# A change to a kernel

A Trainium2 kernel in raw Bass. Each change is traced through the code before it is run; then its result is given, and at the end why.

## The inputs

The reference program's inputs, by name, type and shape:

~~~text
x: float32 [32, 128, 256]
ctx_1024: float32 [32, 128, 256]
L0_attn_past_kv: float32 [16, 16, 16]
L0_attn_W_qkv: float32 [256, 768]
L0_attn_gn_weight: float32 [16]
L0_attn_gn_bias: float32 [16]
L0_xattn_Wq: float32 [256, 256]
L0_xattn_Wk: float32 [256, 256]
L0_xattn_Wv: float32 [256, 256]
L0_xattn_Wo: float32 [256, 256]
L0_xattn_bo: float32 [256]
L0_ffn_router_w: float32 [8, 256]
L0_ffn_w_fc: float32 [8, 256, 1024]
L0_ffn_b_fc: float32 [8, 1024]
L0_ffn_w_proj: float32 [8, 1024, 256]
L0_ffn_b_proj: float32 [8, 256]
~~~

## The kernel

This version passes the check below. Parts that the changes do not touch are left out, as marked.

~~~python
import concourse.bass as bass
from concourse import mybir
from contextlib import ExitStack
import numpy as np
B, T, C = 32, 128, 256
N_TOK = B * T
NH, HD = 16, 16
E, H = 8, 1024
P = 128
NCH = C // P
TW = 32
NT = P // TW
PAIR = TW // HD
HPT = NCH * PAIR
HC = H // P
SLOT = 256
HALVES = SLOT // P
ROW = C + 2
CAP = N_TOK + SLOT
EPS = 1e-5
SCALE = 1.0 / float(np.sqrt(HD))
CROSS = float(NH * HD)
# ... lines 23 to 30 stand in the diff
    def __init__(self, loop, k):
        self.n = ROUND * loop + k
        self.r = k % ROUND
        self.g = loop + k // ROUND
        self.fixed = isinstance(loop, int)
    def exists(self):
        return not self.fixed or 0 <= self.n < B
class Chain:
    def __init__(self, eng, sem, base):
        self.eng, self.sem, self.base, self.k = eng, sem, base, 0
    def link(self, ins, then=None):
        ins.then_inc(self.sem, 1)
        self.k += 1
        self.eng.wait_ge(self.sem, self.base + self.k)
        if then:
            then(self.eng)
def decoder_kernel(nc, x, ctx_in, kv_blocks, w_qkv, gn_scale, gn_shift, wq_t, wk_t, wv_t, wo_t, bo,
                   router_t, w_fc, b_fc, w_proj, b_proj, decay_c, small_c, bits_c, out):
# ... lines 49 to 51 left out
    ds = bass.ds
    ctx = ExitStack()
    with ctx:
# ... lines 55 to 59 left out
        def sem(name):
            return ctx.enter_context(nc.semaphore(name))
        sent = nc.dram_tensor("sent_rows", [E, CAP, ROW], f32, kind="Internal").ap()
        sent_flat = sent.rearrange("e r c -> (e r) c")
        total = nc.dram_tensor("residual_sum", [N_TOK + SLOT, C], f32, kind="Internal").ap()
        small = sb("small", [P, 2 * P + 32])
        bits = sb("bits", [P, BITS], bf16)
# ... lines 67 to 73 left out
        tab_i = sb("tab_i", [1, 4, E], i32)
# ... lines 75 to 78 left out
        decay = ab("decay", [P, NT, HPT * T])
        ident, stat_w = small[:, 0:P], small[:, P:2 * P]
        eps_c, minus_one, one_c, t_c = (small[:, 2 * P + i:2 * P + i + 1] for i in range(4))
        slot_neg = [small[:, 2 * P + 4 + i:2 * P + 5 + i] for i in range(HPT)]
        region = small[:, 2 * P + 8:2 * P + 16]
        lanes8 = small[:, 2 * P + 16:2 * P + 24]
        lane = small[:, 2 * P + 24:2 * P + 25]
        half_neg = small[:, 2 * P + 25:2 * P + 29]
        own_head = [small[:, 2 * P + 29 + j:2 * P + 30 + j] for j in range(PAIR)]
        pad_row = small_c[:, 2 * P + 32:2 * P + 32 + HALVES * ROW].rearrange("p (h c) -> p h c", h=HALVES)
        before_b, ones_b = bits[:, 0:P], bits[:, P:2 * P]
        rows_t = [bits[:, (2 + b) * P:(3 + b) * P] for b in range(NT)]
        rows_s = [bits[:, (6 + b) * P:(7 + b) * P] for b in range(NT)]
        above, below = bits[:, 10 * P:10 * P + TW], bits[:, 10 * P + TW:10 * P + 2 * TW]
        wqk_s = ab("wqk_s", [P, NCH, 2 * C])
        wvr_s = ab("wvr_s", [P, NCH, C])
        wva_s = ab("wva_s", [P, NCH, C])
        wq_s = ab("wq_s", [P, NCH, C])
        wk_s = ab("wk_s", [P, NCH, C])
        wo_s = ab("wo_s", [P, NCH, C])
        bo_s = ab("bo_s", [P, C])
        rt_s = ab("rt_s", [P, NCH, E])
        kvb = ab("kvb", [P, NCH, P])
        gnw = ab("gnw", [P, C])
        gnb = ab("gnb", [P, C])
# ... lines 104 to 114 left out
        bits_f = staging[:, 0:BITS]
        kvb_raw = staging[:, 3 * 512:3 * 512 + C].rearrange("p (k n) -> p k n", k=NCH)
# ... lines 117 to 167 left out
        h_f = [sb(f"h_f{i}", [P, SLOT]) for i in range(2)]
        h_hi = [sb(f"h_hi{i}", [P, SLOT], f32r) for i in range(4)]
        h_lo = [sb(f"h_lo{i}", [P, SLOT], f32r) for i in range(4)]
        xs_hi = sb("xs_hi", [P, NCH, SLOT], f32r)
        xs_lo = sb("xs_lo", [P, NCH, SLOT], f32r)
        y_b = sb("y_b", [P, HALVES, C])
        y_w = sb("y_w", [P, HALVES, C])
        NLAST = N_TOK // (4 * P)
        last_in = [sb(f"last_in{i}", [P, 4, C]) for i in range(NLAST)]
        last_out = [sb(f"last_out{i}", [P, 4, C]) for i in range(NLAST)]
        last_nm = sb("last_nm", [P, NLAST, 4])
        last_rs = sb("last_rs", [P, NLAST, 4])
        last_st = sb("last_st", [P, NLAST, 4, 6])
        last_mv = sb("last_mv", [P, NLAST, 4, 2])
        last_ve = sb("last_ve", [P, NLAST, 4])
        bank = [ctx.enter_context(nc.psum_tensor(f"bank{i}", [P, 512], f32)) for i in range(8)]
        ps_s, (ps_prep, ps_y, bank_g, ps_f) = bank[0:NT], bank[NT:8]
        ps_g = bank_g[:, 0:C]
# ... lines 186 to 192 stand in the diff
            max_scores att_maxed max_T max_out att_scores att_exp att_done o_out o_turned
            rden_done att_norm att_back att_back_out att_proj
            ln2_chain ln2_var ln2_rstd x2_done x2_again x2_T x2_T_out logits lg_out
            top_chain gap_done gap_exp picked ranked rank_read put_chain placed share_chain shared
            tab_chain counts_ready tab_ready raw_split raw_hi w_ready chain_first
            rows_turned rows_in xs_chain xs_ready fc_done h_done h_chain h_split
            y_done y_chain y_biased y_weighted meta_ready last_chain last_var last_rstd_raw last_rstd last_act last_dve out_stored
            passed""".split()
        s = {k: sem(k) for k in names}
        s_load = [sem(f"loaded{i}") for i in range(4)]
        s_sent = [sem(f"sent{i}") for i in range(4)]
        s_total = [sem(f"total_stored{i}") for i in range(4)]
        s_pad = sem("pad_filled")
        s_wraw = sem("weights_loaded")
# ... lines 207 to 213 stand in the diff
            with eng.Fori(0, E // 2 - 1) as pair:
                for k in range(2):
                    body(2 * pair + k, k, True, True)
            body(E - 2, 0, True, False)
            body(E - 1, 1, False, False)
        def first(c, k):
            return c.fixed and c.n < k
# ... lines 221 to 228 stand in the diff
                for k in range(ROUND):
                    step(loop, k)
            for k in range(B - ROUND, B + DRAIN):
                step(0, k)
        def own_columns(v):
            head = v[:, 0, 0:HD]
            return bass.AP(head.tensor, head.offset,
# ... lines 236 to 247 stand in the diff
            def load(c):
                if not first(c, 4):
                    sp.wait_ge(s["xb_done"], c.n - 3)
                    apart(sp)
                    sp.wait_ge(s["prep_T"], c.n - 3)
                    apart(sp)
                sp.dma_start(x_t[c.r][:, :], x[ds(c.n, 1), :, :].rearrange("b t c -> (b t) c"))\
                    .then_inc(s_load[c.r], 16)
                sp.dma_start(c_t[c.r][:, :], ctx_in[ds(c.n, 1), :, :].rearrange("b t c -> (b t) c"))\
                    .then_inc(s_load[c.r], 16)
            def store_total(c):
                sp.wait_ge(s["x2_done"], c.n + 1)
                apart(sp)
# ... lines 261 to 283 stand in the diff
                             w_fc[ds(e, 1), :, :].rearrange("e (k p) n -> p (e k) n", p=P))\
                    .then_inc(s_wraw, 16)
                sp.dma_start(w_raw[:, NCH * H:WROW].rearrange("p (k n) -> p k n", k=HC),
                             w_proj[ds(e, 1), :, :].rearrange("e (k p) n -> p (e k) n", p=P))\
                    .then_inc(s_wraw, 16)
            def step(loop, k):
                if k >= 0:
                    run(load, At(loop, k + 3))
                run(store_total, At(loop, k - 3))
                if isinstance(loop, int) and k == LEAD - 1:
                    sp.dma_start(bfc_s[:, :, :], b_fc).then_inc(s["consts_expert"], 16)
                    sp.dma_start(bproj_s[:, :, :].rearrange("p e c -> p (e c)"),
                                 b_proj.rearrange("e c -> (e c)").partition_broadcast(P))\
                        .then_inc(s["consts_expert"], 16)
                    load_weights(0)
                if k == SPLIT + HC // SPLITS:
# ... lines 300 to 313 stand in the diff
                    apart(sp)
                    sp.dma_start(rows[:, :, :],
                                 sent[ds(e, 1), ds(j * SLOT, SLOT), :].rearrange("e (h p) c -> p (e h) c", p=P))\
                        .then_inc(s_rows, 16)
                if has_after:
                    sp.wait_ge(s["raw_split"], e + 2)
                    apart(sp)
                    load_weights(e + 2)
            experts(sp, expert)
            n_all = sp.value_load(tab_i[0:1, 3, 0:1], min_val=E, max_val=(2 * N_TOK) // SLOT + E)
            sp.wait_ge(s["rows_turned"], n_all + EVER)
            sp.wait_ge(s["meta_ready"], n_all + EVER)
            sp.dma_start(rows[:, :, :], sent[0, 0:SLOT, :].rearrange("(h p) c -> p h c", p=P)).then_inc(s_rows, 16)
            total_v = total[0:N_TOK, :].rearrange("(b p j) c -> b p j c", p=P, j=4)
            out_v = out.rearrange("b t c -> (b t) c").rearrange("(b p j) c -> b p j c", p=P, j=4)
            n_add = sp.value_load(tab_i[0:1, 3, 1:2], min_val=E, max_val=16 * ((2 * N_TOK) // SLOT + E))
            for half in range(HALVES):
                sp.wait_ge(s_added[half], n_add + 16 * EVER)
                apart(sp)
            for b in range(NLAST):
                sp.dma_start(last_in[b][:, :, :], total_v[b]).then_inc(s_last[b], 16)
            for b in range(NLAST):
                sp.wait_ge(s["last_act"], 3 * (b + 1))
                sp.wait_ge(s["last_dve"], b + 1)
                sp.dma_start(out_v[b], last_out[b][:, :, :]).then_inc(s["out_stored"], 16)
            sp.wait_ge(s["out_stored"], 16 * NLAST)
        @block.tensor
        def _(pe):
            mm, tr = nc.tensor.matmul, nc.tensor.transpose
            def tile(r):
# ... lines 344 to 349 stand in the diff
                    for k in range(NCH):
                        at = (i * NCH + k) * P
                        last = tr(ps_prep[:, at:at + P], src[:, k * P:(k + 1) * P], ident)
# ... lines 353 to 358 stand in the diff
                                  xcT[:, 0, k, :], start=(k == 0), stop=(k == NCH - 1))
# ... lines 360 to 365 stand in the diff
                                  xcT[:, 1, k, :], start=(k == 0), stop=(k == NCH - 1))
# ... lines 367 to 372 stand in the diff
                                  start=(k == 0), stop=(k == NCH - 1))
                last.then_inc(s["prep_v"], 1)
            def ret_scores(c):
                pe.wait_ge(s["qk_out"], c.n + 1)
                for k in range(NCH):
                    at = slice(k * PAIR * T, (k + 1) * PAIR * T)
                    for r in range(NT):
                        if k == 0 and not first(c, 1):
                            if first(c, 2):
                                pe.wait_ge(s["ret_decayed"], r + 1)
                            else:
                                pe.wait_ge(s["att_maxed"], 4 * (c.n - 2) + r + 1)
                        last = mm(ps_s[r][:, at], qkT[tile(r), 1, k, :],
                                  q_own[tile(r), k, :, :].rearrange("p j t -> p (j t)"),
                                  start=(k == 0), stop=(k == NCH - 1))
                        if k == NCH - 1:
                            last.then_inc(s["ret_scores"], 1)
# ... lines 390 to 395 stand in the diff
                    else:
                        pe.wait_ge(s["max_out"], c.n - 1)
                for k in range(NCH):
                    at = slice(k * T, (k + 1) * T)
                    for r in range(NT):
                        mm(ps_y[tile(r), at], kvb[:, k, tile(r)], qkT[:, 0, k, :], start=(k == 0), stop=False)
                    for j in range(PAIR):
                        for r in range(NT):
                            h = (k * NT + r) * PAIR + j
# ... lines 405 to 411 left out
            def y_back(c):
                if not first(c, 1):
                    pe.wait_ge(s["qx_out"], c.n)
                for k in range(NCH):
                    last = tr(ps_g[:, k * P:(k + 1) * P], y_raw[:, k * P:(k + 1) * P], ident)
                last.then_inc(s["y_back"], 1)
            def x1_turn(c):
                pe.wait_ge(s["x1_done"], c.n + 1)
                for k in range(NCH):
                    last = tr(ps_g[:, k * P:(k + 1) * P], x1[:, k * P:(k + 1) * P], ident)
# ... lines 422 to 427 stand in the diff
                                  start=(k == 0), stop=(k == NCH - 1))
                last.then_inc(s["qx"], 1)
            def columns(r, b):
# ... lines 431 to 436 stand in the diff
                        for r in range(NT):
                            if k == 0 and j == 0:
                                if first(c, 1):
                                    pe.wait_ge(s["ret_decayed"], 4 + r + 1)
                                else:
                                    pe.wait_ge(s["att_exp"], 4 * (c.n - 1) + r + 1)
                            mm(ps_s[r][:, at], qx_own[c.r % 2][tile(r), k, j, :], kxT[c.r][tile(r), k, :],
                               start=(k == 0 and j == 0), stop=False)
                for b in range(NT):
# ... lines 446 to 451 left out
            def max_turn(c):
                pe.wait_ge(s["att_maxed"], 4 * (c.n + 1))
                if first(c, 1):
# ... lines 455 to 458 left out
            def att_scores(c):
                for k in range(NCH):
                    at = slice(k * PAIR * T, (k + 1) * PAIR * T)
                    for r in range(NT):
                        if k == 0 and (not c.fixed or c.n + 2 < B):
# ... lines 464 to 475 left out
            def att_values(c):
                pe.wait_ge(s["att_exp"], 4 * (c.n + 1))
                if not c.fixed or c.n + 2 < B:
# ... lines 479 to 486 left out
            def o_turn(c):
                pe.wait_ge(s["o_out"], c.n + 1)
                if not first(c, 1):
# ... lines 490 to 499 left out
            def att_proj(c):
                pe.wait_ge(s["att_back_out"], c.n + 1)
                for k in range(NCH):
                    last = mm(ps_f[:, 0:C], attT[:, k, :], wo_s[:, k, :], start=(k == 0), stop=(k == NCH - 1))
                last.then_inc(s["att_proj"], 1)
            def x2_turn(c):
                pe.wait_ge(s["x2_done"], c.n + 1)
                if not first(c, 1):
# ... lines 508 to 511 left out
            def logits(c):
                pe.wait_ge(s["x2_T_out"], c.n + 1)
                for k in range(NCH):
                    last = mm(ps_f[:, 0:E], x2T[:, k, :], rt_s[:, k, :], start=(k == 0), stop=(k == NCH - 1))
                last.then_inc(s["logits"], 1)
            def rank(c):
                pe.wait_ge(s["picked"], c.n + 1)
                if not c.fixed or c.n + 1 < B:
# ... lines 520 to 522 left out
            def step(loop, k):
# ... lines 524 to 530 left out
                run(ret_values, At(loop, k))
                run(prep_turn, At(loop, k + 1))
                run(rank, At(loop, k - 4))
                run(x2_turn, At(loop, k - 3))
                run(gn_mean, At(loop, k))
                run(y_back, At(loop, k))
                run(max_scores, At(loop, k - 1))
                run(att_values, At(loop, k - 2))
                run(logits, At(loop, k - 3))
                run(prep_qk, At(loop, k + 1))
# ... lines 541 to 552 stand in the diff
                    for half in range(HALVES):
                        last = tr(ps_xs[:, k * SLOT + half * P:k * SLOT + (half + 1) * P],
                                  rows[:, half, k * P:(k + 1) * P], ident)
                last.then_inc(s["rows_turned"], 1)
            pe.wait_ge(s["chain_first"], 1)
            pe.sem_inc(s["rows_turned"], EVER)
            turn_rows(0)
            def expert(e, par, has_next, has_after):
                n_slots = pe.value_load(tab_i[0:1, 0, ds(e, 1)], min_val=1, max_val=N_TOK // SLOT)
                before = pe.value_load(tab_i[0:1, 1, ds(e, 1)], min_val=0, max_val=(2 * N_TOK) // SLOT + E)
                pe.wait_ge(s["w_ready"], HC * (e + 1))
                apart(pe)
                whi, wlo = w_hi[par], w_lo[par]
                def fc(g, j):
# ... lines 567 to 571 left out
                    for k in range(NCH):
                        at = k * H + j * P
                        for w, v in ((whi, xs_hi), (whi, xs_lo), (wlo, xs_hi)):
                            last = mm(ps_h[j % 4][:, 0:SLOT], w[:, at:at + P], v[:, k, :],
# ... lines 576 to 590 left out
                    for j in range(HC + 3):
                        if j < HC:
                            fc(g, j)
                        if j >= 3:
                            if j == 3:
                                pe.wait_ge(s["y_biased"], HALVES * g + EVER)
                            proj(g, j - 3)
                        if j == 5:
                            turn_rows(g + 1)
            experts(pe, expert)
# ... lines 601 to 606 stand in the diff
                    .then_inc(s["prep_T_out"], 1)
            def qk_out(c):
                act.wait_ge(s["prep_qk"], c.n + 1)
                A(qkT[:, :, :, :].rearrange("p a k t -> p (a k t)"), ps_prep[:, :], ACT.Copy)
                for j in range(PAIR):
                    last = A(q_own[:, :, j, :], ps_prep[:, 0:C].rearrange("p (k t) -> p k t", k=NCH), ACT.Copy,
                             scale=own_head[j])
                last.then_inc(s["qk_out"], 1)
            def kx_out(c):
                act.wait_ge(s["prep_kx"], c.n + 1)
                A(kxT[c.r][:, :, :].rearrange("p k t -> p (k t)"), ps_prep[:, 0:C], ACT.Copy)\
                    .then_inc(s["kx_out"], 1)
            def v_out(c):
                act.wait_ge(s["prep_v"], c.n + 1)
                A(own_columns(v_ret), ps_prep[:, 0:C].rearrange("p (g j d) -> p g j d", j=PAIR, d=HD), ACT.Copy)
                A(v_att[c.r][:, :, 0:HD], ps_prep[:, C:2 * C].rearrange("p (h d) -> p h d", d=HD), ACT.Copy)\
                    .then_inc(s["v_out"], 1)
            def y_out(c):
                act.wait_ge(s["ret_done"], c.n + 1)
                A(y_raw[:, :], ps_y[:, 0:C], ACT.Copy, accum_out=y_sums[:, 0:1])
                A(y_sq[:, :], ps_y[:, 0:C], ACT.Square, accum_out=y_sums[:, 1:2]).then_inc(s["y_sums"], 1)
            def x1_T_out(c):
                act.wait_ge(s["x1_T"], c.n + 1)
                A(x1T[:, :, :].rearrange("p k t -> p (k t)"), ps_g, ACT.Copy).then_inc(s["x1_T_out"], 1)
            def qx_out(c):
                act.wait_ge(s["qx"], c.n + 1)
                for j in range(PAIR):
                    last = A(qx_own[c.r % 2][:, :, j, :], ps_g.rearrange("p (k t) -> p k t", k=NCH), ACT.Copy,
                             scale=own_head[j])
                last.then_inc(s["qx_out"], 1)
            def max_out(c):
                act.wait_ge(s["max_T"], c.n + 1)
                for i in range(HPT):
                    last = A(max_rows[:, i, :], ps_y[:, 0:T], ACT.Copy, scale=slot_neg[i])
                last.then_inc(s["max_out"], 1)
            def att_exp(c, r):
                act.wait_ge(s["att_scores"], 4 * c.n + r + 1)
                A(att_p[:, r, :], ps_s[r][:, :], ACT.Exp, scale=SCALE).then_inc(s["att_exp"], 1)
            def o_out(c):
                act.wait_ge(s["att_done"], c.n + 1)
                A(att_o[:, :, :].rearrange("p i t -> p (i t)"), ps_y[:, :], ACT.Copy).then_inc(s["o_out"], 1)
            def att_back_out(c):
                act.wait_ge(s["att_back"], c.n + 1)
                A(attT[:, :, :].rearrange("p k t -> p (k t)"), ps_f[:, 0:C], ACT.Copy)\
                    .then_inc(s["att_back_out"], 1)
            def x2_T_out(c):
                act.wait_ge(s["x2_T"], c.n + 1)
                A(x2T[:, :, :].rearrange("p k t -> p (k t)"), ps_f[:, 0:C], ACT.Copy).then_inc(s["x2_T_out"], 1)
            def x2_again(c):
                act.wait_ge(s["x2_done"], c.n + 1)
                A(x2_row[c.r][1][:, 0:C], x2_row[c.r][0][:, 0:C], ACT.Copy).then_inc(s["x2_again"], 1)
            def gap_exp(c):
                act.wait_ge(s["gap_done"], c.n + 1)
                if not first(c, 1):
                    act.wait_ge(s["shared"], c.n)
                A(gap_e[:, :], gap[:, :], ACT.Exp).then_inc(s["gap_exp"], 1)
            PIECE = WROW // HC
            def split_hi(e, par, j):
# ... lines 665 to 667 left out
                A(w_hi[par][:, at], w_raw[:, at], ACT.Copy).then_inc(s["raw_hi"], 1)
            def step(loop, k):
# ... lines 670 to 673 left out
                for r in range(2):
                    run(att_exp, At(loop, k - 2), r)
                run(y_out, At(loop, k))
                for r in range(2, NT):
                    run(att_exp, At(loop, k - 2), r)
                run(x2_T_out, At(loop, k - 3))
                run(prep_T_out, At(loop, k + 1))
                run(x2_again, At(loop, k - 3))
                run(gap_exp, At(loop, k - 4))
                run(o_out, At(loop, k - 2))
# ... lines 684 to 701 stand in the diff
            def xs_high(g):
                act.wait_ge(s["rows_turned"], g + 1 + EVER)
                apart(act)
                A(xs_hi[:, :, :].rearrange("p k t -> p (k t)"), ps_xs[:, :], ACT.Copy).then_inc(s["xs_chain"], 1)
            xs_high(0)
            def expert(e, par, has_next, has_after):
                n_slots = act.value_load(tab_i[0:1, 0, ds(e, 1)], min_val=1, max_val=N_TOK // SLOT)
                before = act.value_load(tab_i[0:1, 1, ds(e, 1)], min_val=0, max_val=(2 * N_TOK) // SLOT + E)
                def slot(g, split):
                    for j in range(HC):
# ... lines 712 to 716 left out
                        apart(act)
                        A(h_f[j % 2][:, :], ps_h[j % 4][:, 0:SLOT], ACT.Gelu_apprx_tanh,
                          bias=bfc_s[:, ds(e, 1), j:j + 1].rearrange("p e j -> p (e j)")
                          if not isinstance(e, int) else bfc_s[:, e, j:j + 1]).then_inc(s["h_done"], 1)
                        if split:
                            split_hi(e + 1, 1 - par, j)
                    xs_high(g + 1)
                slot(before, has_next)
                with act.If(n_slots > 1):
                    with act.Fori(1, n_slots) as i:
                        slot(before + i, False)
            experts(act, expert)
            for b in range(NLAST):
                act.wait_ge(s["last_rstd"], b + 1)
                for j in range(1, 4):
                    A(last_out[b][:, j, :], last_in[b][:, j, :], ACT.Identity, bias=last_nm[:, b, j:j + 1],
                      scale=last_rs[:, b, j:j + 1]).then_inc(s["last_act"], 1)
        @block.vector
        def _(dve):
# ... lines 736 to 741 stand in the diff
                dve.wait_ge(s["max_scores"], 4 * c.n + r + 1)
                V.reduce_max(row_max[:, r, 0:HPT], ps_s[r][:, :].rearrange("p (h s) -> p h s", s=T), AX.X)\
                    .then_inc(s["att_maxed"], 1)
            def gn_moments(c):
                dve.wait_ge(s["gn_mean"], c.n + 1)
                V.tensor_copy(gm[:, :], ps_y[:, C:C + 2]).then_inc(s["gn_moments"], 1)
# ... lines 748 to 753 stand in the diff
                dve.wait_ge(s["gn_rstd"], c.n + 1)
                dve.wait_ge(s["xb_done"], c.n + 1)
                dve.wait_ge(s["y_centred"], c.n + 1)
                ch = Chain(dve, s["ln1_chain"], LN1 * c.n)
                ch.link(V.scalar_tensor_tensor(out=x1_pre[:, :], in0=y_c[:, :], scalar=grstd[:, 0:1],
                                               in1=xb[:, :], op0=ALU.mult, op1=ALU.add))
                V.bn_stats(l1st[:, :], x1_pre[:, :]).then_inc(s["ln1_chain"], 1)
            def ln1_sum(c):
                dve.wait_ge(s["ln1_chain"], LN1 * c.n + 2)
                apart(dve)
# ... lines 764 to 766 left out
            def ln1_norm(c):
                dve.wait_ge(s["ln1_rstd"], c.n + 1)
                if not first(c, 1):
# ... lines 770 to 780 left out
            def ln2_stats(c):
# ... lines 782 to 785 left out
                ch.link(V.bn_stats(l2st[:, :], x2_pre[:, :]), apart)
                ch.link(V.bn_aggr(l2mv[:, :], l2st[:, :]))
                V.tensor_scalar(l2var[:, :], l2mv[:, 1:2], EPS, None, ALU.add).then_inc(s["ln2_var"], 1)
            def ln2_norm(c):
                dve.wait_ge(s["ln2_rstd"], c.n + 1)
                if not first(c, 4):
                    dve.wait_ge(s_sent[c.r], 32 * c.g)
                    dve.wait_ge(s_total[c.r], 16 * c.g)
                V.tensor_scalar(x2_row[c.r][0][:, 0:C], x2_pre[:, :], l2mv[:, 0:1], l2rstd[:, 0:1],
                                ALU.subtract, ALU.mult).then_inc(s["x2_done"], 1)
            def lg_out(c):
                dve.wait_ge(s["logits"], c.n + 1)
                V.tensor_copy(lg[:, :], ps_f[:, 0:E]).then_inc(s["lg_out"], 1)
            def pick(c):
                dve.wait_ge(s["lg_out"], c.n + 1)
# ... lines 801 to 806 stand in the diff
                ch.link(V.tensor_tensor(hot[:, :, :], lanes8.unsqueeze(1).to_broadcast([P, 2, E]),
                                        top_f[:, :].unsqueeze(2).to_broadcast([P, 2, E]), ALU.is_equal))
                V.tensor_tensor(hot_b[:, :], hot[:, 0, :], hot[:, 1, :], ALU.add).then_inc(s["picked"], 1)
            def put(c):
                ch = Chain(dve, s["put_chain"], PUT * c.n)
                dve.wait_ge(s["ranked"], c.n + 1)
                ch.link(V.tensor_tensor(place[:, :], ps_f[:, 0:E], filled[:, :], ALU.add))
                V.tensor_tensor(filled[:, :], ps_f[:, E:2 * E], filled[:, :], ALU.add).then_inc(s["rank_read"], 1)
                ch.link(V.tensor_tensor(place2[:, :, :], hot[:, :, :],
                                        place[:, :].unsqueeze(1).to_broadcast([P, 2, E]), ALU.mult))
# ... lines 817 to 820 left out
            def split_lo(e, par, j):
                at = slice(j * PIECE, (j + 1) * PIECE)
                dve.wait_ge(s["raw_hi"], HC * e + j + 1)
                last = V.tensor_tensor(w_lo[par][:, at], w_raw[:, at], w_hi[par][:, at].bitcast(f32),
# ... lines 825 to 829 left out
            def step(loop, k):
# ... lines 831 to 844 left out
                run(ln1_norm, At(loop, k))
                if SPLIT <= k < SPLIT + HC // SPLITS:
                    for j in range(SPLITS):
                        split_lo(0, 0, SPLITS * (k - SPLIT) + j)
            V.memset(v_ret[:, :, :], 0.0)
            for i in range(4):
                V.memset(v_att[i][:, :, HD:TW], 0.0).then_inc(s["cleared_first"], 1)
            V.memset(row_max[:, :, :], 0.0)
            V.memset(ones_f[:, :], 1.0)
            for i in range(4):
# ... lines 855 to 862 stand in the diff
            steps(dve, step)
            ch = Chain(dve, s["tab_chain"], 0)
            row = tab_f
            V.memset(row[0:1, 3, :], 1.0)
            ch.link(V.tensor_tensor(row[0:1, 2, :], filled[0:1, :], region[0:1, :], ALU.subtract))
            V.tensor_copy(tab_i[0:1, 2, :], row[0:1, 2, :]).then_inc(s["counts_ready"], 1)
            ch.link(V.tensor_scalar(row[0:1, 0, :], row[0:1, 2, :], float(SLOT - 1), None, ALU.add))
            ch.link(V.tensor_copy(tab_i[0:1, 0, :], row[0:1, 0, :]))
            ch.link(V.tensor_scalar(tab_i[0:1, 1, :], tab_i[0:1, 0, :], SLOT.bit_length() - 1, None,
                                    ALU.logical_shift_right))
            ch.link(V.tensor_copy(row[0:1, 0, :], tab_i[0:1, 1, :]))
# ... lines 874 to 879 left out
            ch.link(V.tensor_copy(tab_i[0:1, 0:2, :], row[0:1, 0:2, :]))
            V.tensor_copy(tab_i[0:1, 3, :], row[0:1, 3, :]).then_inc(s["tab_ready"], 1)
            dve.wait_ge(s["tab_ready"], 1)
            dve.sem_inc(s["chain_first"], 1)
            dve.wait_ge(s["consts_expert"], 16 * CONSTS_EXPERT)
# ... lines 885 to 896 left out
            def expert(e, par, has_next, has_after):
                n_slots = dve.value_load(tab_i[0:1, 0, ds(e, 1)], min_val=1, max_val=N_TOK // SLOT)
                before = dve.value_load(tab_i[0:1, 1, ds(e, 1)], min_val=0, max_val=(2 * N_TOK) // SLOT + E)
                def slot(g, split):
                    for j in range(HC):
# ... lines 902 to 908 left out
                        if split:
                            split_lo(e + 1, 1 - par, j)
                    split_rows(g + 1)
                    for half in range(HALVES):
                        dve.wait_ge(s_added[half], 16 * (g + EVER))
                        apart(dve)
# ... lines 915 to 920 left out
                    for half in range(HALVES):
                        bias = bproj_s[:, e, :] if isinstance(e, int) else \
                            bproj_s[:, ds(e, 1), :].rearrange("p e c -> p (e c)")
                        V.tensor_tensor(y_b[:, half, :], ps_out[half][:, 0:C], bias, ALU.add)\
                            .then_inc(s["y_biased"], 1)
                slot(before, has_next)
# ... lines 927 to 954 left out
        def _(pool):
            G = nc.gpsimd
            def xb_(c):
                pool.wait_ge(s_load[c.r], 32 * (c.g + 1))
                if not first(c, 1):
                    pool.wait_ge(s["ln1_chain"], LN1 * (c.n - 1) + 1)
                G.tensor_tensor(xb[:, :], x_t[c.r][:, :], gnb[:, :], ALU.add).then_inc(s["xb_done"], 1)
# ... lines 962 to 969 left out
            def shares(c):
                row1, row2 = x2_row[c.r]
                pool.wait_ge(s["gap_exp"], c.n + 1)
# ... lines 973 to 980 left out
            def rstd(c, out_ap, var_ap, wait, done):
                pool.wait_ge(s[wait], c.n + 1)
                G.tensor_tensor(out_ap, var_ap, half_neg[:, 0:1], ALU.pow).then_inc(s[done], 1)
            def x1_bo_(c):
                pool.wait_ge(s["x1_done"], c.n + 1)
                if not first(c, 4):
                    pool.wait_ge(s["ln2_chain"], LN2 * (c.n - 4) + 1)
                G.tensor_tensor(x1_bo[c.r][:, :], x1[:, :], bo_s[:, :], ALU.add).then_inc(s["x1_bo_done"], 1)
            def send(c):
                pool.wait_ge(s["placed"], c.n + 1)
                apart(pool)
                pool.wait_ge(s["x2_again"], c.n + 1)
                apart(pool)
                for k in range(2):
                    G.indirect_dma_start(sent_flat, bass.IndirectOffsetOnAxis(pos[c.r][:, k:k + 1], 0),
                                         x2_row[c.r][k][:, :], None).then_inc(s_sent[c.r], 16)
            def step(loop, k):
                run(xb_, At(loop, k))
                run(rstd, At(loop, k - 3), l2rstd[:, :], l2var[:, :], "ln2_var", "ln2_rstd")
                run(gn_rstd, At(loop, k))
                run(shares, At(loop, k - 4))
# ... lines 1002 to 1009 stand in the diff
                G.dma_start(total[N_TOK + half * P:N_TOK + (half + 1) * P, :], pad_row[:, half, 0:C])\
                    .then_inc(s_added[half], 16 * EVER)
# ... lines 1012 to 1018 stand in the diff
                before = pool.value_load(tab_i[0:1, 1, ds(e, 1)], min_val=0, max_val=(2 * N_TOK) // SLOT + E)
                with pool.Fori(0, n_slots) as i:
                    g = before + i
                    for half in range(HALVES):
                        pool.wait_ge(s["y_biased"], HALVES * g + half + 1 + EVER)
                        apart(pool)
                        pool.wait_ge(s_added[half], 16 * (g + EVER))
                        apart(pool)
                        G.tensor_scalar(y_w[:, half, :], y_b[:, half, :], meta[:, half, 0:1], None, ALU.mult)\
# ... lines 1028 to 1030 left out
                        apart(pool)
# ... lines 1032 to 1039 left out
def shape_constants():
# ... lines 1041 to 1045 left out
    decay = np.ascontiguousarray(power[order].transpose(1, 0, 2)).astype(np.float32).reshape(P, NT, HPT * T)
    p = np.arange(P)
    small = np.zeros((P, 2 * P + 32 + HALVES * ROW), np.float32)
    small[:, 0:P] = np.eye(P)
    small[:, P:2 * P] = 1.0 / (T * C)
    small[:, 2 * P:2 * P + 4] = EPS, -1.0, 1.0, float(T)
    for i in range(HPT):
        small[:, 2 * P + 4 + i] = np.where(p % TW == i, -1.0, 0.0)
    small[:, 2 * P + 8:2 * P + 16] = np.arange(E) * CAP
    small[:, 2 * P + 16:2 * P + 24] = np.arange(E)
    small[:, 2 * P + 24] = p
    small[:, 2 * P + 25:2 * P + 29] = -0.5
    for j in range(PAIR):
        small[:, 2 * P + 29 + j] = p % TW // HD == j
    for half in range(HALVES):
        small[:, 2 * P + 32 + half * ROW + C + 1] = N_TOK + half * P + p
    bits = np.zeros((P, BITS), np.float32)
    bits[:, 0:P] = p[:, None] < p[None, :]
    bits[:, P:2 * P] = 1.0
    q = p % TW
    for b in range(NT):
        at = slice((2 + b) * P, (3 + b) * P)
        bits[:, at] = (p[None, :] == TW * b + q[:, None]) & (q[:, None] < TW - 1)
        bits[q == TW - 1, at] = p < TW * b
        at = slice((6 + b) * P, (7 + b) * P)
        bits[:, at] = (p[None, :] == TW * b + q[:, None]) & (q[:, None] > 0)
        bits[q == 0, at] = p >= TW * (b + 1)
    c = np.arange(TW)
    at = slice(10 * P, 10 * P + TW)
    bits[:, at] = np.where((c[None, :] > q[:, None]) | (q[:, None] == TW - 1), NEG, 0.0)
    at = slice(10 * P + TW, 10 * P + 2 * TW)
    bits[:, at] = np.where((c[None, :] < q[:, None]) | (q[:, None] == 0), NEG, 0.0)
    return decay, small, bits
def kernel(**inputs):
# ... lines 1080 to 1090 left out
    decay, small, bits = shape_constants()
    data = {
        "x": a["x"], "ctx_in": a["ctx_1024"], "kv_blocks": blocks, "w_qkv": a["L0_attn_W_qkv"],
        "gn_scale": per_channel(a["L0_attn_gn_weight"]), "gn_shift": per_channel(a["L0_attn_gn_bias"]),
        "wq_t": a["L0_xattn_Wq"].T, "wk_t": a["L0_xattn_Wk"].T, "wv_t": a["L0_xattn_Wv"].T,
        "wo_t": wo_rows, "bo": a["L0_xattn_bo"], "router_t": a["L0_ffn_router_w"].T,
# ... lines 1097 to 1099 left out
        "decay_c": decay, "small_c": small, "bits_c": bits,
# ... lines 1101 to 1107 left out
    out = nc.dram_tensor("result", (B, T, C), mybir.dt.float32, kind="ExternalOutput").ap()
# ... lines 1109 to 1111 left out
~~~

## The check

Each version is built for the chip and then run in the instruction-level simulator with its race detector on. The run must end, and the outputs must be finite and agree with the reference within bounds. A version can fail by a data race, a semaphore race, a deadlock, NaN or inf, wrong values, a read of memory that it has not written, or a refusal by the build. The simulator fills memory that was never written with NaN and refuses most reads of bytes that still belong to an earlier tile.

## Change 1, to the kernel above

~~~diff
--- before.py
+++ after.py
@@ -23,8 +23,8 @@
 NEG = -1.0e30
 LEAD = 8
 ROUND = 4
-SPLIT = B + 1
-SPLITS = 4
+SPLIT = B - 4
+SPLITS = 2
 DRAIN = 4
 BITS = 10 * P + 2 * TW
 class At:
@@ -186,7 +186,7 @@
         ps_h = bank[0:4]
         ps_out = bank[4:6]
         ps_xs = bank[6]
-        names = """consts_first consts consts_expert kvb_scaled zeroed cleared_first cleared
+        names = """got_small got_wqk got_wk got_wv got_decay got_mix got_gn got_late consts_expert kvb_scaled bits_out zeroed cleared_first cleared
             prep_T prep_T_out prep_qk qk_out prep_v v_out prep_kx kx_out
             ret_scores ret_decayed ret_done y_sums gn_mean gn_moments gn_chain gn_rstd y_back xb_done y_centred
             ln1_chain ln1_var ln1_rstd x1_done x1_bo_done x1_T x1_T_out qx qx_out
@@ -207,7 +207,7 @@
         s_rows = sem("rows_loaded")
         s_added = [sem(f"rows_added{half}") for half in range(HALVES)]
         s_last = [sem(f"last_loaded{b}") for b in range(NLAST)]
-        CONSTS_FIRST, CONSTS, CONSTS_EXPERT = 6, 8, 2
+        CONSTS_EXPERT = 2
         EVER = 1
         GN, LN1, LN2, TOP, PUT, SHARE = 3, 3, 3, 4, 4, 3
         def experts(eng, body):
@@ -221,8 +221,10 @@
         def run(stage, c, *more):
             if c.exists():
                 stage(c, *more)
-        def steps(eng, step):
+        def steps(eng, step, between=None):
             step(0, -1)
+            if between:
+                between()
             for k in range(LEAD):
                 step(0, k)
             with eng.Fori(LEAD // ROUND, B // ROUND - 1) as loop:
@@ -236,12 +238,10 @@
                            [list(head.ap[0]), [PAIR * TW, NH // PAIR], [TW + HD, PAIR], [1, HD]])
         def apart(eng):
             eng.sem_inc(s["passed"], 1)
-        def pad_rows(eng, some):
-            eng.wait_ge(s["counts_ready"], 1)
-            for e in some:
-                cnt = eng.value_load(tab_i[0:1, 2, e:e + 1], min_val=0, max_val=N_TOK)
-                eng.dma_start(sent[e, ds(cnt, SLOT), :].rearrange("(h p) c -> p h c", p=P),
-                              pad_row).then_inc(s_pad, 16)
+        def pad_rows(eng, e):
+            cnt = eng.value_load(tab_i[0:1, 2, ds(e, 1)], min_val=0, max_val=N_TOK)
+            eng.dma_start(sent[ds(e, 1), ds(cnt, SLOT), :].rearrange("e (h p) c -> p (e h) c", p=P),
+                          pad_row).then_inc(s_pad, 16)
         block = ctx.enter_context(nc.Block())
         @block.sync
         def _(sp):
@@ -261,23 +261,12 @@
                 sp.dma_start(total[ds(c.n * T, T), :], x2_row[c.r][0][:, 0:C])\
                     .then_inc(s_total[c.r], 16)
             load(At(0, 0))
-            for dst, src in ((small[:, :], small_c[:, 0:2 * P + 32]),
-                             (wqk_s[:, :, :], w_qkv[:, 0:2 * C].rearrange("(k p) n -> p k n", p=P)),
-                             (wk_s[:, :, :], wk_t.rearrange("(k p) n -> p k n", p=P)),
-                             (wvr_s[:, :, :], w_qkv[:, 2 * C:3 * C].rearrange("(k p) n -> p k n", p=P)),
-                             (wva_s[:, :, :], wv_t.rearrange("(k p) n -> p k n", p=P)),
-                             (decay[:, :, :], decay_c)):
-                sp.dma_start(dst, src).then_inc(s["consts_first"], 16)
+            sp.dma_start(wqk_s[:, :, :], w_qkv[:, 0:2 * C].rearrange("(k p) n -> p k n", p=P))\
+                .then_inc(s["got_wqk"], 16)
+            sp.dma_start(decay[:, :, :], decay_c).then_inc(s["got_decay"], 16)
             load(At(0, 1))
-            for dst, src in ((kvb_raw, kv_blocks.rearrange("k p n -> p k n")),
-                             (gnw[:, :], gn_scale.partition_broadcast(P)),
-                             (gnb[:, :], gn_shift.partition_broadcast(P)),
-                             (bits_f, bits_c),
-                             (wq_s[:, :, :], wq_t.rearrange("(k p) n -> p k n", p=P)),
-                             (wo_s[:, :, :], wo_t.rearrange("(k p) n -> p k n", p=P)),
-                             (bo_s[:, :], bo.partition_broadcast(P)),
-                             (rt_s[:, :, :], router_t.rearrange("(k p) n -> p k n", p=P))):
-                sp.dma_start(dst, src).then_inc(s["consts"], 16)
+            sp.dma_start(bits_f, bits_c).then_inc(s["got_mix"], 16)
+            sp.dma_start(wo_s[:, :, :], wo_t.rearrange("(k p) n -> p k n", p=P)).then_inc(s["got_late"], 16)
             load(At(0, 2))
             def load_weights(e):
                 sp.dma_start(w_raw[:, 0:NCH * H].rearrange("p (k n) -> p k n", k=NCH),
@@ -300,14 +289,18 @@
                     sp.wait_ge(s["raw_split"], 1)
                     load_weights(1)
             steps(sp, step)
-            pad_rows(sp, range(0, E // 2))
-            sp.wait_ge(s_pad, 16 * E)
+            sp.wait_ge(s["counts_ready"], 1)
+            pad_rows(sp, 0)
             for r in range(4):
                 sp.wait_ge(s_sent[r], 32 * (B // 4))
             sp.wait_ge(s["tab_ready"], 1)
             def expert(e, par, has_next, has_after):
                 n_slots = sp.value_load(tab_i[0:1, 0, ds(e, 1)], min_val=1, max_val=N_TOK // SLOT)
                 before = sp.value_load(tab_i[0:1, 1, ds(e, 1)], min_val=0, max_val=(2 * N_TOK) // SLOT + E)
+                if has_next:
+                    pad_rows(sp, e + 1)
+                sp.wait_ge(s_pad, 16 * (e + 1))
+                apart(sp)
                 with sp.Fori(0, n_slots) as j:
                     sp.wait_ge(s["rows_turned"], before + j + EVER)
                     sp.wait_ge(s["meta_ready"], before + j + EVER)
@@ -344,6 +337,8 @@
                 return slice(r * TW, (r + 1) * TW)
             def prep_turn(c):
                 pe.wait_ge(s_load[c.r], 32 * (c.g + 1))
+                if first(c, 1):
+                    pe.wait_ge(s["got_small"], 16)
                 if not first(c, 1):
                     pe.wait_ge(s["v_out"], c.n)
                 for i, src in enumerate((x_t[c.r], c_t[c.r])):
@@ -353,6 +348,8 @@
                 last.then_inc(s["prep_T"], 1)
             def prep_qk(c):
                 pe.wait_ge(s["prep_T_out"], c.n + 1)
+                if first(c, 1):
+                    pe.wait_ge(s["got_wqk"], 16)
                 for m in range(2 * NCH):
                     for k in range(NCH):
                         last = mm(ps_prep[:, m * P:(m + 1) * P], wqk_s[:, k, m * P:(m + 1) * P],
@@ -360,6 +357,8 @@
                 last.then_inc(s["prep_qk"], 1)
             def prep_kx(c):
                 pe.wait_ge(s["qk_out"], c.n + 1)
+                if first(c, 1):
+                    pe.wait_ge(s["got_wk"], 16)
                 for m in range(NCH):
                     for k in range(NCH):
                         last = mm(ps_prep[:, m * P:(m + 1) * P], wk_s[:, k, m * P:(m + 1) * P],
@@ -367,6 +366,8 @@
                 last.then_inc(s["prep_kx"], 1)
             def prep_v(c):
                 pe.wait_ge(s["kx_out"], c.n + 1)
+                if first(c, 1):
+                    pe.wait_ge(s["got_wv"], 32)
                 for i, w in enumerate((wvr_s, wva_s)):
                     for k in range(NCH):
                         last = mm(ps_prep[:, i * C:(i + 1) * C], xcT[:, i, k, :], w[:, k, :],
@@ -390,6 +391,8 @@
             def ret_values(c):
                 pe.wait_ge(s["ret_decayed"], 4 * (c.n + 1))
                 pe.wait_ge(s["v_out"], c.n + 1)
+                if first(c, 1):
+                    pe.wait_ge(s["kvb_scaled"], 1)
                 if not first(c, 1):
                     if first(c, 2):
                         pe.wait_ge(s["gn_moments"], 1)
@@ -422,6 +425,8 @@
                 last.then_inc(s["x1_T"], 1)
             def qx(c):
                 pe.wait_ge(s["x1_T_out"], c.n + 1)
+                if first(c, 1):
+                    pe.wait_ge(s["got_late"], 64)
                 for m in range(NCH):
                     for k in range(NCH):
                         last = mm(ps_g[:, m * P:(m + 1) * P], wq_s[:, k, m * P:(m + 1) * P], x1T[:, k, :],
@@ -431,6 +436,8 @@
                 return ps_s[r][:, :].rearrange("p (h s) -> p h s", s=T)[:, :, tile(b)]
             def max_scores(c):
                 pe.wait_ge(s["qx_out"], c.n + 1)
+                if first(c, 1):
+                    pe.wait_ge(s["bits_out"], 1)
                 for k in range(NCH):
                     for j in range(PAIR):
                         at = slice((k * PAIR + j) * T, (k * PAIR + j + 1) * T)
@@ -541,12 +548,10 @@
                 run(max_turn, At(loop, k - 1))
                 run(o_turn, At(loop, k - 2))
                 run(prep_kx, At(loop, k + 1))
-            pe.wait_ge(s["consts_first"], 16 * CONSTS_FIRST)
-            pe.wait_ge(s["kvb_scaled"], 1)
-            pe.wait_ge(s["consts"], 16 * CONSTS)
-            pe.wait_ge(s["zeroed"], 1)
-            pe.wait_ge(s["cleared"], 1)
-            steps(pe, step)
+            def between():
+                pe.wait_ge(s["got_small"], 16)
+                pe.wait_ge(s["cleared"], 1)
+            steps(pe, step, between)
             def turn_rows(g):
                 pe.wait_ge(s_rows, 16 * (g + 1))
                 for k in range(NCH):
@@ -601,6 +606,18 @@
         @block.scalar
         def _(act):
             A = nc.scalar.activation
+            for dst, src, done in (
+                    (small[:, :], small_c[:, 0:2 * P + 32], "got_small"),
+                    (wk_s[:, :, :], wk_t.rearrange("(k p) n -> p k n", p=P), "got_wk"),
+                    (wvr_s[:, :, :], w_qkv[:, 2 * C:3 * C].rearrange("(k p) n -> p k n", p=P), "got_wv"),
+                    (wva_s[:, :, :], wv_t.rearrange("(k p) n -> p k n", p=P), "got_wv"),
+                    (kvb_raw, kv_blocks.rearrange("k p n -> p k n"), "got_mix"),
+                    (gnw[:, :], gn_scale.partition_broadcast(P), "got_gn"),
+                    (gnb[:, :], gn_shift.partition_broadcast(P), "got_gn"),
+                    (wq_s[:, :, :], wq_t.rearrange("(k p) n -> p k n", p=P), "got_late"),
+                    (bo_s[:, :], bo.partition_broadcast(P), "got_late"),
+                    (rt_s[:, :, :], router_t.rearrange("(k p) n -> p k n", p=P), "got_late")):
+                act.dma_start(dst, src).then_inc(s[done], 16)
             def prep_T_out(c):
                 act.wait_ge(s["prep_T"], c.n + 1)
                 A(xcT[:, :, :, :].rearrange("p a k t -> p (a k t)"), ps_prep[:, :], ACT.Copy)\
@@ -684,18 +701,21 @@
                 run(qk_out, At(loop, k + 1))
                 run(max_out, At(loop, k - 1))
                 run(kx_out, At(loop, k + 1))
+                if isinstance(loop, int) and k == 0:
+                    bits_out()
                 if SPLIT <= k < SPLIT + HC // SPLITS:
                     for j in range(SPLITS):
                         split_hi(0, 0, SPLITS * (k - SPLIT) + j)
-            act.wait_ge(s["consts_first"], 16 * CONSTS_FIRST)
-            act.wait_ge(s["consts"], 16 * CONSTS)
-            A(bits[:, :], bits_f, ACT.Copy)
-            A(kvb[:, :, :], kvb_raw, ACT.Copy, scale=CROSS).then_inc(s["kvb_scaled"], 1)
-            act.wait_ge(s["cleared"], 1)
-            steps(act, step)
+            def between():
+                act.wait_ge(s["got_mix"], 32)
+                A(kvb[:, :, :], kvb_raw, ACT.Copy, scale=CROSS).then_inc(s["kvb_scaled"], 1)
+                act.wait_ge(s["cleared"], 1)
+            def bits_out():
+                A(bits[:, :], bits_f, ACT.Copy).then_inc(s["bits_out"], 1)
+            act.wait_ge(s["got_small"], 16)
+            steps(act, step, between)
             act.wait_ge(s["gap_exp"], B)
             A(gelu_warm[:, :], half_neg[:, 0:1], ACT.Gelu_apprx_tanh)
-            pad_rows(act, range(E // 2, E))
             act.wait_ge(s["consts_expert"], 16 * CONSTS_EXPERT)
             act.wait_ge(s["tab_ready"], 1)
             act.sem_inc(s["h_done"], EVER)
@@ -736,6 +756,8 @@
             V = nc.vector
             def ret_decay(c, r):
                 dve.wait_ge(s["ret_scores"], 4 * c.n + r + 1)
+                if r == 0 and first(c, 1):
+                    dve.wait_ge(s["got_decay"], 16)
                 V.tensor_tensor(ret_p[:, r, :], ps_s[r][:, :], decay[:, r, :], ALU.mult)\
                     .then_inc(s["ret_decayed"], 1)
             def att_max(c, r):
@@ -748,6 +770,8 @@
             def gn_centre(c):
                 dve.wait_ge(s["gn_moments"], c.n + 1)
                 dve.wait_ge(s["y_back"], c.n + 1)
+                if first(c, 1):
+                    dve.wait_ge(s["got_gn"], 32)
                 V.scalar_tensor_tensor(out=y_c[:, :], in0=ps_g, scalar=gm[:, 0:1], in1=gnw[:, :],
                                        op0=ALU.subtract, op1=ALU.mult).then_inc(s["y_centred"], 1)
             def ln1_stats(c):
@@ -801,6 +825,8 @@
                 apart(dve)
                 ch = Chain(dve, s["top_chain"], TOP * c.n)
                 ch.link(V.max(top[:, :], lg[:, :]), apart)
+                if not first(c, 1):
+                    dve.wait_ge(s["gap_exp"], c.n)
                 V.tensor_tensor(gap[:, :], top[:, 1:2], top[:, 0:1], ALU.subtract).then_inc(s["gap_done"], 1)
                 ch.link(V.max_index(top_i[:, :], top[:, :], lg[:, :]))
                 ch.link(V.tensor_copy(top_f[:, :], top_i[:, 0:2]))
@@ -855,8 +881,7 @@
                 dve.wait_ge(s["cleared_first"], 4)
                 last = V.memset(v_att[i][:, :, HD:HD + 1], 1.0)
             last.then_inc(s["cleared"], 1)
-            dve.wait_ge(s["consts_first"], 16 * CONSTS_FIRST)
-            dve.wait_ge(s["consts"], 16 * CONSTS)
+            dve.wait_ge(s["got_small"], 16)
             V.tensor_copy(filled[:, :], region)
             V.tensor_copy(tok[:, :], lane).then_inc(s["zeroed"], 1)
             dve.wait_ge(s["zeroed"], 1)
@@ -1002,8 +1027,9 @@
                 run(rstd, At(loop, k), l1rstd[:, :], l1var[:, :], "ln1_var", "ln1_rstd")
                 run(x1_bo_, At(loop, k))
                 run(send, At(loop, k - 4))
-            pool.wait_ge(s["consts_first"], 16 * CONSTS_FIRST)
-            pool.wait_ge(s["consts"], 16 * CONSTS)
+            pool.wait_ge(s["got_gn"], 32)
+            pool.wait_ge(s["got_small"], 16)
+            pool.wait_ge(s["got_late"], 64)
             pool.wait_ge(s["zeroed"], 1)
             steps(pool, step)
             for half in range(HALVES):
@@ -1012,7 +1038,6 @@
             for r in range(4):
                 pool.wait_ge(s_sent[r], 32 * (B // 4))
                 pool.wait_ge(s_total[r], 16 * (B // 4))
-            pool.wait_ge(s_pad, 16 * E)
             pool.wait_ge(s["tab_ready"], 1)
             def expert(e, par, has_next, has_after):
                 n_slots = pool.value_load(tab_i[0:1, 0, ds(e, 1)], min_val=1, max_val=N_TOK // SLOT)
~~~

### Trace

1. The hunks in diff order, without judgement.
- Constants: `SPLIT` 33 to 28, `SPLITS` 4 to 2. Moves the first weight split (`w_raw`, `w_hi[0]`, `w_lo[0]`).
- Names: `consts_first` and `consts` go. Eight `got_*` semaphores and `bits_out` come. `CONSTS_EXPERT` stays 2.
- `steps`: an optional `between()` runs after `step(0, -1)`.
- `pad_rows`: now one expert, `sent[ds(e, 1), ds(cnt, SLOT), :]`, with `s_pad` += 16.
- SP loads: `wqk_s`, `decay`, `bits_f`, `wo_s` only.
- SP expert phase: pad 0 before the experts, pad `e + 1` inside expert `e`, wait `16 * (e + 1)`.
- PE: first-trip waits in `prep_turn`, `prep_qk`, `prep_kx`, `prep_v`, `ret_values`, `qx`, `max_scores`. `between` waits `got_small` and `cleared`.
- ACT: ten constant DMAs. `kvb` is scaled in `between`, `bits` copied in step 0, padding removed.
- DVE: waits for `got_decay`, `got_gn`, `got_small`, and a wait on `gap_exp` before `gap`.
- Pool: waits on `got_gn`, `got_small`, `got_late`. The wait `s_pad, 16 * E` is removed.

2. Split timing. `HC` = 1024/128 = 8, so 8/2 = 4 steps, k = 28..31. The static tail is `range(B - ROUND, B + DRAIN)` = 28..35, so all four run once, with pieces 0..7. The dynamic loop passes k = 0..3 and the head k = -1..7, so none repeats. On SP, `k == SPLIT + HC // SPLITS` is 32, also in the tail, and waits for `raw_split` 1, which follows from DVE step 31. Does `w_hi[0]` or `w_lo[0]` share bytes with an attention buffer still live at k = 28? Those definitions are left out, so this stays open and is not used as a finding.

3. Constant counts. `got_small` 1 DMA, wait 16. `got_wqk` 16, `got_wk` 16, `got_decay` 16. `got_wv` has `wvr_s` and `wva_s`, wait 32. `got_gn` has two, wait 32. `got_mix` has `bits_f` from SP and `kvb_raw` from ACT, wait 32. `got_late` has `wo_s` from SP and `wq_s`, `bo_s`, `rt_s` from ACT, wait 64. Every wait asks for the full sum, so no partial count is trusted although two queues feed some of them. The DMAs are plain copies into SBUF, legal from SP and ACT.

4. Readers of constants on PE. `ident` is first read in `prep_turn(0)` after `got_small`. `wqk_s`, `wk_s`, `wv*` have their waits. `kvb` is read in `ret_values(0)` after `kvb_scaled`. `wq_s` is read after `got_late` 64, and that wait on the same queue precedes `wo_s` in `att_proj` and `rt_s` in `logits`. `stat_w` follows `got_small`. `bits` is first needed in `max_scores(0)`, which waits for `bits_out`, and `rank` comes later on PE. All close.

5. Readers elsewhere. ACT waits `got_small` before `qk_out` uses `own_head`. DVE waits it before `filled`, `tok` and later `lanes8`. `decay` is gated at r = 0, ahead of the other r on that queue. `gnw` is gated in `gn_centre`. Pool waits for `gnb`, `half_neg` and `bo_s` before its steps. Closed.

6. Does ACT write `v_ret` before DVE's memsets, now that `cleared` is waited only in `between`? `prep_kx` is the last stage of PE's step, and `prep_v(0)` waits `kx_out` 1, which needs `prep_kx(0)` of `step(0, -1)`. So `prep_v(0)` cannot sit in step -1 before it without a deadlock, and it follows PE's own `pe.wait_ge(s["cleared"], 1)`. `v_out(0)` waits `prep_v` 1 and is therefore ordered.

7. Can `bits_out` deadlock? ACT issues it in step 0 after `kx_out(1)`, which needs `prep_kx(1)` at the end of PE step 0. `max_scores(0)` runs in PE step 1. No cycle. `bits_f` is read later than before. The base of `staging` is left out. If it is `w_raw`, `load_weights(0)` at SP k = 7 comes after `store_total(At(0, 4))` and its `x2_done` 5, which lies downstream of `max_scores(0)`. For another base the page gives no line.

8. The `gap` wait. `pick(c)` waits `gap_exp` c, that is, `gap_exp(c - 1)`. ACT issues that in step c + 3, after `att_exp`, `y_out`, `x2_T_out`, `prep_T_out` and `x2_again`. `pick(c)` itself needs `logits(c)`, which PE issues in step c + 3 after `ret_values`, `prep_turn`, `x2_turn` and `att_values`. So the ACT stages ahead of `gap_exp(c - 1)` already have their inputs. `gap_exp(c - 1)` also needs `shared` c - 1, from Pool's step c + 2. No cycle shows.

9. Padding, first trip. SP runs `pad_rows(sp, 0)`: a DMA, `then_inc(s_pad, 16)`, with no wait on it. It then waits for `s_sent` and `tab_ready`; neither is fed by the pad. Expert 0 has `has_next`, so `pad_rows(sp, e + 1)` issues pad 1 on the same semaphore. Then comes `sp.wait_ge(s_pad, 16 * (e + 1))` with value 16. Pads 0 and 1 may both be in flight, so up to 32 increments can arrive and any 16 pass the wait.

10. Does the queue order pad 0 before pad 1? The Trainium skill, on DMA, says completion is not FIFO per issuing engine, and that when two DMAs in flight share a semaphore a wait for the earlier one's count can pass on the later one's increments. Both pads have a count of 128 on dim 0 of both sides, hence up to 16 engines each. Each engine posts its own +1, so engines ahead can supply pad 1's increments while another engine still owes pad 0's. Nothing between the two DMAs waits for the first.

11. Middle trip, pair = 1, k = 0, e = 2. Value 32 was reached in expert 1, with pad 2 already issued there. Expert 2 issues pad 3 and waits for 48. Pads 2 and 3 have both been issued by then. Rows of expert 1 are loaded in between, behind waits on `rows_turned` and `meta_ready`. At e = 6 the wait is 112 with pad 7 issued. Only e = 7, wait 128 = 16 * 8 with no later pad, asks for the sum of all pads issued.

12. What hangs on it: the `rows` load reads `sent[ds(e, 1), ds(j * SLOT, SLOT), :]`, whose last slot includes the padded rows just after `cnt`. With the wait ambiguous, that read is not ordered after its pad. The old code waited once for `16 * E`, the full sum. The neighbouring code keeps in-flight transfers apart: `s_load` has four semaphores and `s_last` one per block.

13. Pool's dropped `s_pad` wait. SP's rows load now carries the order, since Pool's printed `meta[:, half, 0:1]` follows the row data. The meta copy itself is left out. ACT's removed padding takes no other printed wait with it.

14. Weighing. Constants, `between`, the split indices and `gap` close on printed lines, with buffer aliasing left open. The fault that follows from printed lines is `wait_ge(s_pad, 16 * (e + 1))`, reachable by increments of two unordered DMAs in expert 0. The unordered read of `sent` is its consequence. The forecast is a semaphore race at the first expert's pad wait. The main doubt is whether the detector treats same-queue DMAs as ordered.

Verdict before the run: it fails with a semaphore race (chance of passing: 17 in 100).

### Result

The version failed with a semaphore race.

~~~text
SemaphoreRace: SP (I-342) waits for semaphore $215 pad_filled >= 16, which can be met by SP (I-272) (incremented it to 16) and also by SP (I-338) (incremented it to 32): on hardware the wait may pass after either.
~~~

## Trying a fix

Steps 9 to 11 found this fault: I-342 is the `pad_filled` wait for 16, I-272 likely pad 0 and I-338 pad 1. A repair can order pad `e + 1` after the wait for pad `e`; moving its issue below that wait needs no second semaphore.

~~~diff
--- before.py
+++ after.py
@@ -298,8 +298,8 @@
                 n_slots = sp.value_load(tab_i[0:1, 0, ds(e, 1)], min_val=1, max_val=N_TOK // SLOT)
                 before = sp.value_load(tab_i[0:1, 1, ds(e, 1)], min_val=0, max_val=(2 * N_TOK) // SLOT + E)
+                sp.wait_ge(s_pad, 16 * (e + 1))
+                apart(sp)
                 if has_next:
                     pad_rows(sp, e + 1)
-                sp.wait_ge(s_pad, 16 * (e + 1))
-                apart(sp)
                 with sp.Fori(0, n_slots) as j:
                     sp.wait_ge(s["rows_turned"], before + j + EVER)
~~~

When expert `e` waits for `16 * (e + 1)`, only pads 0 to `e` have been issued, so the count is their full sum. Pad `e + 1` is issued after the wait and writes another expert's rows, while the next expert waits for it before loading them. The last wait is 128 for eight pads. No semaphore is added and no wait cycle arises. The remaining risk is a hidden second fault, such as overlap in the left-out buffer definitions. Chance of passing: 83 in 100.

The patched version passed the check.

The run confirms that moving the issue of pad `e + 1` below the wait for pad `e` removes the race; the patched version was not run on a chip. It cures the fault: each wait needs every pad increment issued so far. Two neighbouring pads can no longer be in flight together, but padding ahead during an expert's row loads stays. Only `pad_rows` raises `pad_filled` in the printed lines, which supports the try's "likely".

## Why change 1 failed

The deciding rule is in the message and on the Trainium skill's DMA page: completion is not FIFO per issuing engine, and a later DMA's early engine completions can fill an earlier one's count. Before the change, SP and Pool waited for `16 * E` = 128, the sum of all eight pads, which no subset can reach.

On a chip. A chip could be harmed by this mechanism: the `rows` load may read `sent` before its pad rows land. Pad e is issued well before its wait, so how often is not known; not run.

The trace in hindsight. The forecast was right. Steps 9 and 10 decided it. Step 11's later counts hold: 48 at e = 2 with 64 issued, 112 at e = 6 with 128 issued, and the sum of all pads issued, 128, only at e = 7. A sentence of step 13 is false, without effect on the forecast: it says that ACT's removed padding takes no other printed wait with it, but the old `pad_rows` began with `eng.wait_ge(s["counts_ready"], 1)`, so ACT lost that wait too; its printed wait for `tab_ready`, which DVE raises later, covers it. The result settles step 14's doubt for this case: the detector does not treat the increments of these two DMAs of one queue on one semaphore as ordered. Steps 2 and 7 left buffer aliasing open, and steps 6, 8 and 13 leaned partly on left-out lines; in step 8 these include the place of `att_scores` in PE's step. The patched version leaves those parts of the change as they were, so the simulator raised nothing there; that says nothing about a chip.

To carry over. When one wait for a whole batch of DMAs is split into waits for each, and the next DMA is issued ahead on the same semaphore, check at every wait that each increment it does not count is ordered after the wait, or after the increments that it counts; otherwise the later DMA can meet it.
